# A change to a kernel

A Trainium2 kernel in raw Bass. Each change is traced through the code before it is run; then its result is given, and at the end why.

## The inputs

The reference program's inputs, by name, type and shape:

~~~text
L0_attn_x: float32 [4, 1024, 128]
L0_attn_wq: float32 [128, 128]
L0_attn_wk: float32 [128, 128]
L0_attn_wv: float32 [128, 128]
L0_attn_wo_w: float32 [128, 128]
L0_attn_wo_b: float32 [128]
L0_ffn_gate_w: float32 [128, 8]
L0_ffn_gate_b: float32 [8]
L0_ffn_w1: float32 [8, 128, 512]
L0_ffn_b1: float32 [8, 512]
L0_ffn_w2: float32 [8, 512, 128]
L0_ffn_b2: float32 [8, 128]
L1_attn_Wq: float32 [128, 128]
L1_attn_Wk: float32 [128, 128]
L1_attn_Wv: float32 [128, 128]
L1_attn_Wo: float32 [128, 128]
L1_ffn_w_gate: float32 [352, 128]
L1_ffn_w_up: float32 [352, 128]
L1_ffn_w_down: float32 [128, 352]
~~~

## The kernel

This version passes the check below. Parts that the changes do not touch are left out, as marked.

~~~python
import math
import struct
from contextlib import ExitStack
import concourse.bass as bass
from concourse import mybir
P = 128
HALF = 512
TH = HALF // P
DK = 8
G = 4
NG = 4
T = 8
NH = 2
E, FC = 8, 4
BLK = 16
NB = 4
PHASES = [(0, 0), (0, 1), (1, 0), (0, 2), (1, 1), (0, 3), (1, 2), (1, 3)]
PHASE_OF = {lb: p for p, lb in enumerate(PHASES)}
STEPS = [[(g, qh, kt) for qh in range(NH) for g in range(NG) for kt in range(T)],
         [(g, qh, kt) for qh in range(NH) for g in range(NG) for kt in range(TH * (qh + 1))]]
QUADS = [[(g, qt, kh) for qh in range(NH) for g in range(NG) for qt in range(TH * qh, TH * qh + TH)
          for kh in range(NH if layer == 0 else 1 + qh)] for layer in range(2)]
NT = 2 * T + E - 1
RING = 7
AHEAD = 12
LEAD = 26
W_STEPS, W_FIRST, X_STEPS = 12, 7, 4
POOL_STEPS = 8
class Plan:
    def __init__(self):
        self.slots = []
        self.start = []
        self.place = {}
        at = LEAD + AHEAD
        for layer, b in PHASES:
            self.start.append(at)
            at += len(STEPS[layer])
        self.end = at
        for p, (layer, b) in enumerate(PHASES):
            i = self.start[p]
            for s in STEPS[layer]:
                self.slot(i)["step"] = (p,) + s
                self.slot(i + 1)["pv"] = (p,) + s
                g, qh, kt = s
                if g % 2 and kt == self.kts(p, qh) - 1:
                    self.slot(i + 1)["out"] = (p, g // 2, qh)
                    self.force(i + 2, ("fin", p, g // 2, qh))
                i += 1
            i = self.start[p] - AHEAD
            for q in QUADS[layer]:
                self.slot(i)["quad"] = (p,) + q
                g, qt, kh = q
                if qt % TH == TH - 1 and kh == (NH - 1 if layer == 0 else qt // TH):
                    self.slot(i)["combine"] = (p, g, qt // TH)
                    self.force(i + 1, ("mtr", p, g, qt // TH))
                    self.slot(i + 2)["sp"].append(("rows", p, g, qt // TH))
                i += 1
        self.prepare(0, 0)
        self.weights(12)
        for b in range(2):
            self.slot(LEAD + AHEAD - 2 + 24 * b)["sp"].append(("zero", b))
        for p, (layer, b) in enumerate(PHASES):
            if layer == 0:
                self.finish(p)
                if p:
                    self.tiles(p)
            else:
                self.finish(p)
            if p + 1 < len(PHASES):
                if PHASES[p + 1][0] == 0:
                    self.prepare(p + 1, self.start[p] + 2 if p else self.gated[p] + 2 * T + 2)
                    if p == 0:
                        self.tiles(p)
                else:
                    lead = max(self.start[p], self.done[PHASE_OF[0, PHASES[p + 1][1]]]) + 1
                    self.prepare(p + 1, lead)
        self.number()
    def kts(self, p, qh):
        return T if PHASES[p][0] == 0 else TH * (qh + 1)
    def slot(self, i):
        while len(self.slots) <= i:
            self.slots.append(dict(step=None, pv=None, out=None, quad=None, combine=None, xs=[], act=[],
                                   late=[], pool=[], sp=[], small=[[] for _ in range(4)]))
        return self.slots[i]
    def force(self, i, event):
        self.slot(i)["xs"].append(event)
        return i
    def put(self, i, event, most=2):
        while len(self.slot(i)["xs"]) >= most:
            i += 1
        return self.force(i, event)
    def chain(self, key, i, steps, every=1):
        place = max(self.place.get(key, 0), 4 * i)
        at = []
        for e in steps:
            self.slot(place // 4)["small"][place % 4].append(e)
            at.append(place // 4)
            place += every
        self.place[key] = place
        return at
    done = {}
    def finish(self, p):
        layer, b = PHASES[p]
        for h in range(NH):
            i = self.start[p] + len([s for s in STEPS[layer] if s[1] <= h]) + 2
            if layer == 0:
                self.put(i - 12, ("cT", p, h))
            i = self.put(i, ("of", p, h))
            i = self.put(i + 1, ("fp", p, h))
        self.done[p] = max(self.done.get(p, 0), i + 1)
        if layer == 1:
            self.done[p] = max(self.done[p], self.ffn_done[p] + 1)
            self.slot(self.done[p])["sp"].append(("put", b))
        return i
    ffn_done = {}
    moved = 0
    def tiles(self, p):
        layer, b = PHASES[p]
        i = self.gated[p]
        for c in range(2 * T):
            self.slot(i + 1 + c)["pool"].append(("scatter", p, c))
        first = max(i + 3 + 2 * T, self.moved + 1)
        for n in range(2):
            self.slot(max(i + 1 + 2 * T, self.moved + 1))["sp"].append(("wt", p, n))
            self.slot(max(i + 2 + 2 * T, self.moved + 1))["sp"].append(("xs", p, n))
        to = {0: self.start[1] - 10, 1: self.start[3] - 4, 2: self.start[5] - 4, 3: self.start[6] - 8}[b]
        j = self.put(first, ("y", p, -1))
        self.slot(j + 1)["sp"].append(("xs", p, 2))
        for n in range(NT):
            i = max(j + 1, first + n * (to - first) // NT)
            j = self.put(i, ("unit", p, n))
            j = self.put(j + 1, ("y", p, n))
            self.slot(j + 1)["sp"].append(("ys", p, n))
            if n + 2 < NT:
                self.slot(j + 1)["sp"].append(("wt", p, n + 2))
            if n + 3 < NT:
                self.slot(j + 1)["sp"].append(("xs", p, n + 3))
        self.moved = j + 1
        i = j + 2
        for k in range(2):
            for t in range(T):
                i = max(i, j + 2)
                self.slot(i + t // 2)["pool"].append(("gather", p, k, t))
            i = self.chain("comb", i + T // 2 + 1, [("comb", p, k, h) for h in range(NH)], 2)[-1] + 1
        self.done[p] = max(self.done.get(p, 0), i + 1)
    gated = {}
    def weights(self, i):
        self.chain("w", i, [("wq", k) for k in range(W_FIRST)])
        self.place["w"] = 4 * self.start[0] + 8
        at = self.chain("w", 0, [("wq", k) for k in range(W_FIRST, W_STEPS)], 2)[-1]
        for m in range(3):
            at = self.put(at + 1, ("wT", m))
        self.slot(at + 1)["sp"].append(("ones",))
    def prepare(self, p, at):
        layer, b = PHASES[p]
        if layer == 0 and b:
            self.slot(max(0, at - 3))["sp"].append(("x", b))
        i = self.chain("ln", at, [("stats", p, t) for t in range(0, T, 2)]
                       + [("means", p, t) for t in range(0, T, TH)] + [("var", p)])[-1]
        self.slot(i)["pool"].append(("rstd", p))
        i = self.chain("ln", i + 1, [("norm", p, t) for t in range(0, T, 2)])[-1]
        for h in range(NH):
            i = self.put(i + 1, ("xT", p, h), 3)
        first = i
        for q in (1, 0):
            for h in range(NH):
                if layer == 0:
                    i = self.put(i + 1, ("pj", p, q, h, "a"), 3)
                    i = self.put(i, ("pj", p, q, h, "b"), 3)
                    if p:
                        self.slot(i)["pool"].append(("sum", p, q, h))
                        self.slot(i + 1)["pool"].append(("rem", p, q, h))
                    else:
                        self.slot(i + 1)["small"][3].append(("rem", p, q, h))
                    self.slot(i + 1)["act"].append(("hi", p, q, h))
                    self.slot(i + 1)["late"].append(("mid", p, q, h))
                else:
                    i = self.put(i + 1, ("pj", p, q, h, ""), 3)
                    self.slot(i + 1)["act"].append(("mid", p, q, h))
                self.slot(i + 2)["pool"].append(("lo", p, q, h))
                if q == 0 or h:
                    self.slot(i + (3 if p or q or not h else 10))["sp"].append(("store", p, q, h))
        for h in range(NH):
            for g in range(NG):
                self.slot(i + (6, 8 if p else 11)[h] + g)["sp"].append(("load", p, h, g))
        if layer == 0:
            j = self.put(i + 1 if p else self.start[0] + 2, ("lg", p))
        for h in range(NH):
            i = self.put(i + 1, ("v", p, h))
        if layer == 0:
            j = self.chain("gate", j + 1, [("best", p, t) for t in range(0, T, 2)]
                           + [("which", p, t) for t in range(0, T, 2)] + [("diff", p)])[-1]
            self.slot(j)["late"].append(("gates", p))
            j = self.chain("gate", j + 1, [(k, p) for k in ("soft0", "soft1", "soft2", "hits", "scan", "weigh", "cw")])[-1]
            j = self.put(j + 1, ("rt", p))
            j = self.chain("gate", j + 1, [(k, p) for k in ("need", "round", "ends", "starts", "place", "own",
                                                            "posf", "pos", "past", "upto", "whose")])[-1]
            self.gated[p] = max(i, j)
        else:
            for h in range(NH):
                j = self.chain("fp4", first + 1, [("xq", p, h, k) for k in range(X_STEPS)])[-1]
                i = max(i, self.rounding(j + 1, ("xq", p, h)))
                i = self.put(i + 1, ("xqT", p, h))
            for t in range(T):
                i = self.put(i + 1, ("gu", p, t, 0))
                i = self.put(i, ("gu", p, t, 1))
                j = self.chain("fp4", i + 1, [("hq", p, t, k) for k in range(X_STEPS)])[-1]
                k = self.rounding(j + 1, ("hq", p, t))
                k = self.put(k + 1, ("turn", p, t))
                self.place["pool"] = max(self.place["pool"], k)
                self.ffn_done[p] = self.put(k + 1, ("down", p, t))
                i = max(i, j + 1)
    def rounding(self, i, what):
        i = max(i, self.place.get("pool", 0))
        self.slot(i)["late"].append(("abs",) + what)
        for k in range(0, POOL_STEPS, 2):
            i += 1
            self.slot(i)["pool"].append(("round",) + what + (k,))
        self.place["pool"] = i
        self.place["fp4"] = 4 * (i + 1)
        return i
    def number(self):
        self.steps, self.quads, self.outs, self.mtrs, self.combines, self.masks = {}, {}, {}, {}, {}, {}
        self.xs, self.by, self.fins, self.ring = {}, {}, {}, []
        self.parts, self.parts0, self.pools = {}, {}, {}
        self.at = {"E": {}, "M": {}, "X": {}}
        taken = {"A": 0, "D": 0}
        mid = 0
        for s in self.slots:
            if s["step"] is not None:
                self.steps[s["step"]] = len(self.steps)
                p, g, qh, kt = s["step"]
                if PHASES[p][0] == 1 and kt // TH == qh:
                    self.masks[s["step"]] = len(self.masks)
            if s["quad"] is not None:
                self.quads[s["quad"]] = len(self.quads)
            if s["out"] is not None:
                self.outs[s["out"]] = len(self.outs)
            if s["combine"] is not None:
                self.combines[s["combine"]] = len(self.combines)
            for j in range(4):
                for kind, key, n in (("E", s["step"], self.steps), ("M", s["quad"], self.quads)):
                    if key is not None:
                        k = 4 * n[key] + j
                        self.at[kind][k] = len(self.ring)
                        self.ring.append((kind, k))
            for e in s["xs"]:
                who = "D" if e[0] in ("pj", "lg", "rt", "mtr", "fin", "gu", "down", "fp") else "A"
                k = len(self.xs)
                self.xs[e] = k
                self.by[e] = (who, taken[who])
                taken[who] += 1
                self.at["X"][k] = len(self.ring)
                self.ring.append(("X", e))
                if e[0] == "fin":
                    self.fins[e[1:]] = len(self.fins)
                if e[0] == "mtr":
                    self.mtrs[e[1:]] = len(self.mtrs)
                if e[0] == "pj" and e[4] != "a":
                    self.parts[e[1:4]] = len(self.parts)
                    if e[4] == "b":
                        self.parts0[e[1:4]] = len(self.parts0)
            s["pool"].sort(key=lambda e: e[0] in ("scatter", "gather"))
            for e in s["pool"]:
                if e[0] == "round" and e[-1] == POOL_STEPS - 2:
                    self.pools[e[1:-1]] = len(self.pools)
    def bank(self, kind, k):
        return self.at[kind][k] % RING
PLAN = Plan()
def two_layer_block(nc, x, wqa0, wqb0, wka0, wkb0, wv0, wo0, gate_w, gate_b, w1, b1, w2, b2wo,
                    wq1, wk1, wv1, wo1, wg, wu, wd, rope_c, rope_s, ident_d, diag_d, expert_d, out,
                    scratch):
    f32, bf16, u32 = mybir.dt.float32, mybir.dt.bfloat16, mybir.dt.uint32
    ALU, ACT, X = mybir.AluOpType, mybir.ActivationFunctionType, mybir.AxisListType.X
    plan = PLAN
    B, S, D = x.shape
    H = NG * G
    F = w1.shape[2]
    F1 = wg.shape[0]
    FC1 = -(-F1 // P)
    FL = F1 - (FC1 - 1) * P
    SCALE = 1.0 / math.sqrt(DK)
    EPS = 1e-5
    VC = DK + 1
    VW = 3 * VC
    OW = 32
    MROW = 6 * DK
    ROWS = MROW + 2
    NEG = -1e30
    ONES = struct.unpack("f", struct.pack("I", 0x3F803F80))[0]
    NX = 3
    SPLIT, SHIFT = 2.0 ** 22 + 1.0, 1.5 * 2.0 ** 22
    WHOLE = 1.5 * 2.0 ** 23
    ctx = ExitStack()
    with ctx:
        def sb(name, shape, dt=f32):
            return ctx.enter_context(nc.sbuf_tensor(name, shape, dt))
        def ps(name, width):
            return ctx.enter_context(nc.psum_tensor(name, [P, width], f32))
        def sem(name):
            return ctx.enter_context(nc.semaphore(name))
        names = ["wqa0", "wqb0", "wka0", "wkb0", "wv0", "wo0", "wq1", "wk1", "wv1", "wo1"]
        W = {n: sb("s_" + n, [P, D]) for n in names}
        gw = sb("gw", [P, E])
        gb = sb("gb", [P, E])
        b2s = sb("b2s", [E + 1, D])
        one = sb("one", [P, P])
        upper = sb("upper", [P, P])
        reset = sb("reset", [P, E * 2 * T])
        count_up = sb("count_up", [P, NT])
        rc = sb("rc", [P, S])
        rs = sb("rs", [P, S])
        ident = sb("ident", [P, P])
        diag = sb("diag", [P, HALF])
        expert = sb("expert", [P, E])
        identb = sb("identb", [P, P], bf16)
        laterb = sb("laterb", [P, P], bf16)
        wgT = sb("wgT", [P, F1])
        wuT = sb("wuT", [P, F1])
        wdT = sb("wdT", [P, FC1, D])
        warm = sb("warm", [P, 1])
        minus_half = sb("minus_half", [P, T])
        w1r = [sb(f"w1r{i}", [P, F]) for i in range(2)]
        w2r = [sb(f"w2r{i}", [P, FC, D]) for i in range(2)]
        b1r = [sb(f"b1r{i}", [P, FC]) for i in range(2)]
        xg = [sb(f"xg{i}", [P, D]) for i in range(2)]
        yx = [sb(f"yx{i}", [P, D + P]) for i in range(2)]
        xr = [sb(f"xr{i}", [P, T, D]) for i in range(NX)]
        xn = [sb(f"xn{i}", [P, T, D]) for i in range(2)]
        flip = sb("flip", [P, S])
        stats = sb("stats", [P, T, 6])
        mv = sb("mv", [P, T, 2])
# ... lines 333 to 338 left out
        QX = [sb(f"QX{i}", [P, NH, H // 2, HALF], bf16) for i in range(2)]
        KX = [sb(f"KX{i}", [P, H // 2, S], bf16) for i in range(2)]
        VX = [sb(f"VX{i}", [P, T, H // 2 * VW]) for i in range(2)]
        PR = sb("PR", [P, 2, G * HALF])
# ... lines 343 to 362 left out
        before = sb("before", [P, E * 2 * T + E])
# ... lines 364 to 378 left out
        NBK = (2 * FC1 * D + F1) // BLK
# ... lines 380 to 410 left out
        def keys(t, h, lo, hi, rows):
            r = 64 * (h % 2)
            return t[r:r + rows, h // 2, lo:hi]
        def queries(t, h, lo, hi, rows):
            r = 64 * (h % 2)
            return t[r:r + rows, lo // HALF, h // 2, lo % HALF:(hi - 1) % HALF + 1]
        xs = [nc.dram_tensor(f"rows_in{i}", (NT * P, D), f32, kind="Internal").ap() for i in range(2)]
        ys = [nc.dram_tensor(f"rows_out{i}", (NT * P, D), f32, kind="Internal").ap() for i in range(2)]
# ... lines 419 to 422 left out
        PARTS = ((0, 0, 1, 1, 0, 2), (0, 1, 0, 1, 2, 0))
# ... lines 424 to 429 left out
]
# ... lines 431 to 439 left out
        def tile(p, n):
            return NT * PHASES[p][1] + n
        def tile_before(N, k):
            return PHASE_OF[0, (N - k) // NT], (N - k) % NT
        def values(p, h, kt):
            g, j = h // G, h % G
            at_ = VW * (G * (g // 2) + j) + VC * (g % 2)
            return VX[p % 2][:, kt, at_:at_ + 2 * VC]
        def mm(dst, lhsT, rhs, start=True, stop=True, **kw):
            return nc.tensor.matmul(dst, lhsT, rhs, start=start, stop=stop, **kw)
        def turn(dst, src):
            return nc.tensor.transpose(dst, src, ident[0:src.shape[0], 0:src.shape[0]])
        def copy(dst, src):
            return nc.scalar.activation(dst, src, ACT.Copy)
        def flat(t, i):
            return t[:, TH * i:TH * i + TH, :].rearrange("p t d -> p (t d)")
        def blocks(t):
            return t.rearrange("p (n k) -> p n k", k=BLK)
        def wide(t, n):
            return t[:, 0:n // BLK].rearrange("p (n o) -> p n o", o=1).to_broadcast([P, n // BLK, BLK])
        def bank(e):
            return ring[plan.bank("X", plan.xs[e])]
        def filled(e):
            return plan.xs[e] + 1
        def freed(e):
            who, k = plan.by[e]
            return s_freed[who], k + 1
        def turned(N):
            return yx[(N + 1) % 2][:, D:D + P]
        def sums(n):
            return hid[n % 2][:, :] if n in (2, 3) else ra[:, n % 2, :]
        def left(n):
            return oT[n % 2][:, :] if n in (2, 3) else rb[:, n % 2, :]
        def quantized(w):
            if w[0] == "xq":
                return flat(xn[1], w[2]), flat(xn[1], w[2]), HALF
            return hs[:, :], hq[:, :], F1
        with nc.Block() as block:
            @block.sync
            def _(sp):
# ... lines 480 to 492 left out
                for s in plan.slots:
                    for e in s["sp"]:
# ... lines 495 to 499 left out
                        if e[0] == "zero":
                            sp.dma_start(xs[e[1]].rearrange("(n p) d -> p n d", p=P),
                                         diag[:, 0:D].rearrange("p (o d) -> p o d", o=1).to_broadcast([P, NT, D])).then_inc(s_zd[e[1]], 16)
                        if e[0] == "ones":
# ... lines 504 to 547 left out
                        if e[0] == "wt":
# ... lines 549 to 552 left out
                            if N >= 2:
                                sp.wait_ge(*freed(("unit",) + tile_before(N, 2)))
                                sp.wait_ge(s_x, filled(("y",) + tile_before(N, 2)))
                            ex = sp.value_load(whose[b % 2][0:1, n:n + 1], min_val=0, max_val=E - 1)
# ... lines 557 to 561 left out
                            sp.dma_start(b1r[N % 2][:, :], b1[:, bass.ds(ex * FC, FC)]).then_inc(s_wt[N % 2], 16)
                        if e[0] == "xs":
                            _, p, n = e
                            b, N = PHASES[p][1], tile(p, n)
                            sp.wait_ge(s_sc[b], 16 * 2 * T)
                            if N >= 2:
                                P_, n_ = tile_before(N, 2)
                                sp.wait_ge(s_x, filled(("y", P_, n_ - 1)))
                            sp.dma_start(xg[N % 2][:, :], xs[b % 2][P * n:P * n + P, :]).then_inc(s_xg[N % 2], 16)
                        if e[0] == "ys":
                            _, p, n = e
# ... lines 573 to 577 left out
                            sp.dma_start(ys[b % 2][P * n:P * n + P, :], yx[N % 2][:, 0:D]).then_inc(s_ys[N % 2], 16)
                        if e[0] == "put":
                            b = e[1]
                            p = PHASE_OF[1, b]
                            sp.wait_ge(*freed(max([("fp", p, NH - 1), ("down", p, T - 1)], key=plan.xs.get)))
                            sp.dma_start(out_v[b], xr[b % NX][:, :, :]).then_inc(s_out[b], 16)
                for b in range(B):
# ... lines 585 to 595 left out
            def _(pool):
# ... lines 597 to 602 left out
                def clear(i):
                    v3 = VX[i][:, :, :].rearrange("p t (n w) -> p (t n) w", w=VW)
                    nc.gpsimd.memset(v3[:, :, DK:VW:2 * VC], 1.0).then_inc(s_pre, 1)
                    nc.gpsimd.memset(v3[:, :, VC:2 * VC], 0.0).then_inc(s_pre, 1)
# ... lines 607 to 615 left out
                def pace(s, late=False):
                    if s["pv"] is not None and not late:
                        pool.wait_ge(s_pv, plan.steps[s["pv"]] + 1)
                    elif s["quad"] is not None:
                        pool.wait_ge(s_mr, 4 * (plan.quads[s["quad"]] + 1))
                for s in plan.slots:
                    for e in s["pool"]:
# ... lines 623 to 645 left out
                        if e[0] == "scatter":
# ... lines 647 to 649 left out
                            if c == 0:
# ... lines 651 to 653 left out
                                if b >= 2:
                                    for i in range(2):
                                        pool.wait_ge(s_xg[i], 16 * ((NT * (b - 1) + 1 - i) // 2))
                            nc.gpsimd.indirect_dma_start(xs[b % 2], bass.IndirectOffsetOnAxis(at[b % 2][:, c:c + 1], 0),
                                                         xn[0][:, c % T, :], None).then_inc(s_sc[b], 16)
                        if e[0] == "gather":
# ... lines 660 to 706 left out
            def _(act):
# ... lines 708 to 723 left out
                for i, s in enumerate(plan.slots):
# ... lines 725 to 728 left out
                    exps(s, (0, 1))
                    if s["out"] is not None:
                        k = plan.outs[s["out"]]
                        act.wait_ge(s_pv, plan.steps[s["pv"]] + 1)
# ... lines 733 to 750 left out
                    for e in s["xs"]:
# ... lines 752 to 781 left out
                        if e[0] == "unit":
                            N = tile(*e[1:])
# ... lines 784 to 828 left out
            def _(pe):
                pe.wait_ge(s_wA, 16 * len(loads_a))
                def vacant(kind, k):
                    r = plan.at[kind][k] - RING
                    if r >= 0:
                        was, of = plan.ring[r]
                        if was == "E":
                            pe.wait_ge(s_ex, of + 1)
                        if was == "M":
                            pe.wait_ge(s_mr, of + 1)
                        if was == "X":
                            pe.wait_ge(*freed(of))
                def products(s, pair):
                    step, quad = s["step"], s["quad"]
                    if step is not None:
                        p, g, qh, kt = step
                        n = plan.steps[step]
# ... lines 846 to 849 left out
                        if masked and plan.masks[step] == 0:
                            pe.wait_ge(s_later, 2)
                    if quad is not None:
                        p_, g_, qt, kh = quad
                        n_ = plan.quads[quad]
# ... lines 855 to 857 left out
                    for j in (2 * pair, 2 * pair + 1):
                        if step is not None:
                            vacant("E", 4 * n + j)
                        if quad is not None:
                            vacant("M", 4 * n_ + j)
                        if step is not None:
                            h, k = G * g + j, 4 * n + j
                            ins = mm(ring[plan.bank("E", k)][:, off:HALF], keys(KX[p % 2], h, P * kt, P * kt + P, ROWS),
                                     queries(QX[p % 2], h, HALF * qh + off, HALF * qh + HALF, ROWS), stop=not masked)
                            if not masked:
                                ins.then_inc(s_e, 1)
                        if quad is not None:
                            h, k = G * g_ + (j ^ 1), 4 * n_ + j
                            mm(ring[plan.bank("M", k)][:, 0:w], queries(QX[p_ % 2], h, P * qt, P * qt + P, MROW),
                               keys(KX[p_ % 2], h, HALF * kh, HALF * kh + w, MROW)).then_inc(s_m, 1)
                    if step is not None and masked:
                        for j in (2 * pair, 2 * pair + 1):
                            mm(ring[plan.bank("E", 4 * n + j)][:, off:off + P], laterb[:, :], identb[:, :],
                               start=False).then_inc(s_e, 1)
                for s in plan.slots:
                    products(s, 0)
                    if s["pv"] is not None:
                        p, g, qh, kt = s["pv"]
                        n = plan.steps[s["pv"]]
# ... lines 882 to 899 left out
                    for e in s["xs"]:
                        vacant("X", plan.xs[e])
                        dst = bank(e)
                        if e[0] == "xT":
# ... lines 904 to 945 left out
                        if e[0] == "unit":
                            N = tile(*e[1:])
# ... lines 948 to 951 left out
                        if e[0] == "y":
# ... lines 953 to 956 left out
                            if n >= 0:
                                pe.wait_ge(*freed(("unit",) + e[1:]))
                                for fc in range(FC):
                                    ins = mm(dst[:, 0:D], hid[N % 2][:, P * fc:P * fc + P],
# ... lines 961 to 1021 left out
            def _(dve):
# ... lines 1023 to 1025 left out
                def own():
                    if counted:
                        dve.wait_ge(s_dve, counted)
                def count(ins):
                    nonlocal counted
                    counted += 1
                    ins.then_inc(s_dve, 1)
                def link(ins):
                    count(ins)
                    own()
# ... lines 1036 to 1081 left out
                ROUTING = ("soft0", "soft1", "soft2", "hits", "scan", "need", "round", "ends", "starts", "place", "own",
# ... lines 1083 to 1266 left out
                for s in plan.slots:
# ... lines 1268 to 1270 left out
                    maxima(s, (2, 3))
                    if s["combine"] is not None:
                        layer = PHASES[s["combine"][0]][0]
                        dve.wait_ge(s_mr, 4 * (plan.quads[s["quad"]] + 1))
# ... lines 1275 to 1279 left out
                    for e in s["small"][2]:
                        small_step(e)
                    for e in s["xs"]:
                        if plan.by[e][0] != "D":
                            continue
# ... lines 1285 to 1346 left out
def kernel(**inputs):
# ... lines 1348 to 1351 left out
    D, S, E = 128, 1024, 8
# ... lines 1353 to 1381 left out
    for name, v in arrays.items():
        v = arrays[name] = np.ascontiguousarray(v)
        args.append(nc.dram_tensor("in_" + name, v.shape, mybir.dt.from_np(v.dtype), kind="ExternalInput").ap())
    out = nc.dram_tensor("out_0", a["L0_attn_x"].shape, mybir.dt.float32, kind="ExternalOutput").ap()
    scratch = nc.dram_tensor("scratch", (2, 2, 16, 6, 8, S), mybir.dt.bfloat16, kind="Internal").ap()
# ... lines 1387 to 1390 left out
~~~

## The check

Each version is built for the chip and then run in the instruction-level simulator with its race detector on. The run must end, and the outputs must be finite and agree with the reference within bounds. A version can fail by a data race, a semaphore race, a deadlock, NaN or inf, wrong values, a read of memory that it has not written, or a refusal by the build. The simulator fills memory that was never written with NaN and refuses most reads of bytes that still belong to an earlier tile.

## Change 1, to the kernel above

~~~diff
--- before.py
+++ after.py
@@ -85,7 +85,12 @@
     def force(self, i, event):
         self.slot(i)["xs"].append(event)
         return i
-    def put(self, i, event, most=2):
+    def put(self, i, event, most=0):
+        if not most:
+            for k in range(3):
+                if not self.slot(i + k)["xs"]:
+                    return self.force(i + k, event)
+            most = 2
         while len(self.slot(i)["xs"]) >= most:
             i += 1
         return self.force(i, event)
~~~

### Trace

1. The diff has one hunk. `put` gets default `most=0`. In that case it first takes the first slot among i, i+1, i+2 whose `xs` is empty, and otherwise falls back to the old search with `most = 2`. Calls that pass 3 (`xT`, `pj`) keep the old rule. Affected are cT, of, fp, y, unit, wT, lg, rt, v, xqT, gu, turn and down. No buffer or semaphore is renamed; slot numbers, ring order and counts follow from `number()`.

2. Do semaphore counts still agree? `filled`, `freed` and `vacant` all read `plan.xs`, `plan.by` and `plan.ring`, built by `number()` after placement, and the printed engine bodies walk the same `plan.slots`. A move is therefore seen consistently on each engine.

3. Can order inside a chain invert? `j = self.put(i, ("unit", p, n))` then `j = self.put(j + 1, ("y", p, n))`, with `xs`/`wt` at `j + 1`: each follows the returned slot. For `gu`, the second call starts at the first's slot and lands there or later. `turn` raises `place["pool"]` to its own slot, so the next `abs` is not earlier. These relations hold.

4. What does not move: steps and quads are fixed by `start`. Starts are 38, 102, 166, 214, ... (64 steps in layer 0, 16+32=48 in layer 1). Phase 2 is (1,0), and its quads begin at `self.start[p] - AHEAD` = 166-12 = 154. Does its preparation still finish before slot 154?

5. Forced events: mtr of phase 0 at 34, 42, ..., 90 and of phase 1 at 98, 106, ..., 154; fin at 55, 71, 87, 103, 119, 135, 151. `prepare(0,0)`: pj at 5 to 8, lg at 40, first gate chain ends at 43, second at 45, rt at 46, last chain ends at 49, so `gated[0]` = 49. `finish(0)`: cT at 60 and 92, of at 72 and 104, fp at 73 and 105.

6. `prepare(1, 67)`: norm at 69, xT at 70 and 71, pj at 72 to 75, lg at 76. The v events were at 76 and 77; now 77 and 78. rt was at 82 beside mtr; now 83.

7. `tiles(0)`: first = 68, to = 92, so the tiles run as tightly as slots allow.
Old rule: y(-1) 68; tile 0 at 69/70; tile 1 at 77/78; tile 2 at 79/80; tile 3 at 81/83; then two slots each, to tile 22 at 120/121.
New rule: tile 0 at 69/70 (70 by fallback); tile 1 at 76/79; tile 2 at 80/81; tile 3 at 84/85; tile 4 at 86/88; tile 5 at 89/91; tile 6 at 93/94; tile 9 at 100/101; tile 10 at 102/103; tile 11 at 104/107; tile 15 at 115/116; tile 17 at 120/121; tile 18 at 123/124; tile 21 at 129/131; tile 22 at 132/133.

8. Gather and combine: old j=121 gives comb at 128 and 134, `done[0]` = 136. New j=133 gives gathers from 135, comb at 140, gathers from 141, comb at 146, `done[0]` = 148.

9. `lead = max(self.start[p], self.done[...]) + 1` for phase 2: old 137, new 149.
Old: norm 139, xT 140/141, pj 142 to 145 when those slots have room, loads of h=0 at `i + 6 + g` = 151 to 154, just ahead of quads at 154.
New: stats end at 150, norm 151, xT no earlier than 152 and 153, pj no earlier than 154 to 157, loads of h=0 no earlier than 163. `tiles(1)` and `finish(1)` were placed before this and can only push those later.

10. Consequence at slot 154: PE runs `products(s, 0)` first, whose quad reads `queries(QX[p_ % 2], ...)` and `keys(KX[p_ % 2], ...)` of phase 2. Those bytes come from the `load` event on sp, slot 163 or later, after `store`, after the phase's pj. The pj matmuls come in the `for e in s["xs"]` loop, after that slot's products on the same PE stream. The Trainium skill's PSUM page states that matmuls start and complete in program order, so pj cannot overtake the quad.

11. Would the quad wait for its load? The lines after `n_ = plan.quads[quad]` are left out. A matmul reading DMA-written SBUF needs the DMA's full semaphore count, as the skill's DMA page says, so the passing version needs such a wait. PE then waits for a load whose data depends on PE's own later pj. The cycle does not depend on timing. Without the wait it would instead be a race on QX/KX.

12. Remaining: weights land at 43 to 45 as before; later phases get the same kind of delay but are never reached. Forecast: plan construction finishes, since it checks no deadline; the kernel then stops at the first quads of phase 2, a deadlock on every schedule, ahead of any value error.

Verdict before the run: it deadlocks (chance of passing: 4 in 100).

### Result

The version deadlocked.

~~~text
DeadlockException: Deadlock detected!
simulate(): machine quiescent with 19 timeline(s) still parked — deadlock:
  core 0 I-1105: parked on SemWait { wait: SyncWait { sync_type: semaphore, id: 122, ant_name: Some("s_xD"), wait_mode: sem_ge_imm, wait_value: Some(46), wait_reg: None }, receive_overhead_ns: 0 }
  core 0 I-14048: parked on SemWait { wait: SyncWait { sync_type: semaphore, id: 138, ant_name: Some("s_op0"), wait_mode: sem_ge_imm, wait_value: Some(192), wait_reg: None }, receive_overhead_ns: 12 }
  core 0 I-25487: parked on SemWait { wait: SyncWait { sync_type: semaphore, id: 118, ant_name: Some("s_m"), wait_mode: sem_ge_imm, wait_value: Some(513), wait_reg: None }, receive_overhead_ns: 11 }
  core 0 I-3634: parked on SemWait { wait: SyncWait { sync_type: semaphore, id: 133, ant_name: Some("s_mid"), wait_mode: sem_ge_imm, wait_value: Some(9), wait_reg: None }, receive_overhead_ns: 35 }
[cut]
~~~

## Why change 1 failed

Another version passed the same check. Against the failing version:

~~~diff
--- before.py
+++ after.py
@@ -133,8 +133,8 @@
         self.slot(j + 1)["sp"].append(("xs", p, 2))
         for n in range(NT):
             i = max(j + 1, first + n * (to - first) // NT)
-            j = self.put(i, ("unit", p, n))
-            j = self.put(j + 1, ("y", p, n))
+            j = self.put(i, ("unit", p, n), 0 if p else 2)
+            j = self.put(j + 1, ("y", p, n), 0 if p else 2)
             self.slot(j + 1)["sp"].append(("ys", p, n))
             if n + 2 < NT:
                 self.slot(j + 1)["sp"].append(("wt", p, n + 2))
~~~

The new empty-slot search in `put` stretches the tile events of phase 0. `unit`/`y` now skip a slot that already holds an event, such as a forced `mtr` or `fin`, whenever one of the three slots tried is empty (the `y` of tile 10 still falls back to 103, beside a `fin`), so tile 22 ends at 133 instead of 121 and `done[0]` becomes 148 instead of 136. `lead` is then 149. Phase 2's norm falls at 151, `xT` at 152 or later, `pj` at 154 or later, its h=0 loads at 163 or later. Its quads stay fixed at `self.start[p] - AHEAD` = 154.

In slot 154 PE runs `products(s, 0)` before its `xs` loop. It waits for operands whose load follows store, `mid` and `pj`, and that `pj` stands behind the wait on PE. The message fits: 513 = 4·128 + 1 is phase 2's first quad product, and `s_mid` 9 is its first `mid` after eight. The park on `s_op0` 192 is likely PE's.

The rule comes from the code: data for a fixed slot must be produced in earlier slots of the in-order stream. `0 if p else 2` restores the dense search for phase 0: tile 22 at 118/119, `done[0]` 134, loads from 149. That cures the order. On a chip the same wait cycle would hang; the skill's hang page names unsatisfiable waits as a cause.

The trace in hindsight. Steps 9 to 11 decided it, on the arithmetic of steps 7 and 8. Recounted: tile 1 at 76/79, tile 11 at 104/107, tile 22 at 132/133, combs at 140 and 146, `done[0]` 148, lead 149, quads at 154. Step 11 rested on left-out lines for PE's wait on the loads; the parked `s_op0` and `s_m` waits settle that doubt in favour of a deadlock over a race on QX/KX. The `s_xD` value 46 also fits: 45 D events precede slot 154 in the new plan, so the 46th is the `mtr` forced there, behind that slot's products.

To carry over. When a change moves events in a static schedule that mixes movable and fixed slots, recompute the last producer's slot (here `done`, `lead`, `pj`, load) and compare it with the fixed consumer slot on the same in-order engine.
